# A change to a kernel

A Trainium2 kernel in raw Bass. Each change is traced through the code before it is run; then its result is given, and at the end why.

## The inputs

The reference program's inputs, by name, type and shape:

~~~text
x: float32 [4, 512, 512]
ctx_512: float32 [4, 512, 128]
L0_xattn_W0: float32 [8, 128, 64]
L0_xattn_a_self0: float32 [8, 64]
L0_xattn_a_neigh0: float32 [8, 64]
L0_xattn_b0: float32 [8, 64]
L0_xattn_W1: float32 [8, 512, 64]
L0_xattn_a_self1: float32 [8, 64]
L0_xattn_a_neigh1: float32 [8, 64]
L0_xattn_b1: float32 [8, 64]
L0_ffn_Wr: float32 [512, 1]
L0_ffn_br: float32 [1]
L0_ffn_W1: float32 [512, 2048]
L0_ffn_b1: float32 [2048]
L0_ffn_W2: float32 [2048, 512]
L0_ffn_b2: float32 [512]
L1_xattn_Wq: float32 [2048, 512]
L1_xattn_w_kc_q: float32 [16, 128, 384]
L1_xattn_w_kc_kv: float32 [16, 128, 128]
L1_xattn_W_qr: float32 [16, 384, 64]
L1_xattn_W_kr: float32 [16, 128, 64]
L1_xattn_Wo: float32 [512, 2048]
L1_ffn_SU_ug: float32 [512]
L1_ffn_SU_dp: float32 [2048]
L1_ffn_Wscale_ug: float32 [4096]
L1_ffn_Wscale_dp: float32 [512]
L1_ffn_W_up: float32 [2048, 512]
L1_ffn_W_gate: float32 [2048, 512]
L1_ffn_W_down: float32 [512, 2048]
~~~

## The kernel

This version passes the check below. Parts that the changes do not touch are left out, as marked.

~~~python
from contextlib import ExitStack
import concourse.bass as bass
from concourse import mybir
ALU = mybir.AluOpType
ACT = mybir.ActivationFunctionType
AX = mybir.AxisListType
F32 = mybir.dt.float32
P = 128
B, N, D = 4, 512, 512
NT = N // P
T = B * NT
KD = D // P
F_IN = 128
GH, GO = 8, 64
# ... lines 15 to 18 left out
XH, XR = 16, 64
# ... lines 20 to 24 left out
def layernorm_stats(dve, act, x_res, stats, mean_var, std, rstd, sems):
    stats_done, var_done, std_done, rstd_done = sems
    def on_vector(before=lambda t: None):
        for t in range(T):
            before(t)
            dve.bn_stats(stats[:, t, :], x_res[:, t, :]).then_inc(stats_done, 1)
        dve.wait_ge(stats_done, T)
        for t in range(T):
            dve.bn_aggr(mean_var[:, t, :], stats[:, t, :]).then_inc(stats_done, 1)
        dve.wait_ge(stats_done, 2 * T)
        dve.tensor_scalar(std[:, :], mean_var[:, :, 1], LN_EPS, None, ALU.add).then_inc(var_done, 1)
        dve.wait_ge(std_done, 1)
        dve.reciprocal(rstd[:, :], std[:, :]).then_inc(rstd_done, 1)
        dve.wait_ge(rstd_done, 1)
    def on_scalar():
        act.wait_ge(var_done, 1)
        act.activation(std[:, :], std[:, :], ACT.Sqrt).then_inc(std_done, 1)
    return on_vector, on_scalar
def gat_step(nc, sem, d, x_res, ident, ident_ready, ffn_w1, ffn_w2, ffn_loaded):
    with ExitStack() as ctx:
        sb = lambda name, shape: ctx.enter_context(nc.sbuf_tensor(name, shape, F32))
        ps = lambda name, shape: ctx.enter_context(nc.psum_tensor(name, shape, F32))
        mean_var = sb("g_mean_var", [P, T, 2])
        std, rstd = sb("g_std", [P, T]), sb("g_rstd", [P, T])
# ... lines 49 to 62 left out
        NA, NE = 4, 5
        base = sb("g_base", [P, NA, N])
        expo = sb("g_expo", [P, NE, N])
        neg_max, sums, rsums = sb("g_neg_max", [P, 8]), sb("g_sums", [P, 8]), sb("g_rsums", [P, 8])
        probs_t = sb("g_probs_t", [P, 2, NT, N])
        low, high = sb("g_low", [P, N]), sb("g_high", [P, N])
        product = low
        stats = high[:, 0:T * 6].rearrange("p (t s) -> p t s", t=T)
        neigh_ps = [ps(f"g_neigh_ps{i}", [P, N]) for i in range(2)]
        relu_ps = [ps(f"g_relu_ps{i}", [P, N]) for i in range(2)]
        turn_ps = [ps(f"g_turn_ps{i}", [P, N]) for i in range(2)]
# ... lines 74 to 76 left out
        ln_sems = [sem("g_stats_done"), sem("g_var_done"), sem("g_std_done"), sem("g_rstd_done")]
# ... lines 78 to 80 left out
        relu_ready, expo_ready, exp_done = sem("g_relu_ready"), sem("g_expo_ready"), sem("g_exp_done")
        rsum_ready, probs_ready = sem("g_rsum_ready"), sem("g_probs_ready")
        turned, turn_free = sem("g_turned"), sem("g_turn_free")
# ... lines 84 to 87 left out
        TILES = GH * NT
        L_USES = 1 + NT + TILES
        USES = 2 * L_USES + NT
        assert USES % 2 == 0
        LAG = 4
# ... lines 93 to 123 left out
        def _(pe):
# ... lines 125 to 127 left out
            with pe.Fori(0, B) as b:
# ... lines 129 to 135 left out
                for layer in range(2):
# ... lines 137 to 167 left out
                    def attend(h, ks):
# ... lines 169 to 174 left out
                        half = (h % 2) * GO
# ... lines 176 to 248 left out
        def _(dve):
# ... lines 250 to 269 left out
            with dve.Fori(0, B) as b:
                M_STEPS = 2 * NT + NT + 1 + NT
                for t in range(NT):
                    dve.tensor_scalar(mask[:, t, :], x_res[:, bass.ds(b * NT + t, 1), :].rearrange("p a c -> p (a c)"),
                                      mean_var[:, bass.ds(b * NT + t, 1), 0], rstd[:, bass.ds(b * NT + t, 1)],
                                      ALU.subtract, ALU.mult).then_inc(mask_step, 1)
# ... lines 276 to 283 left out
                dve.tensor_scalar(mask_max[:, :], row_min[:, :], MASK_VAL, None, ALU.mult).then_inc(mask_step, 1)
                dve.wait_ge(mask_step, b * M_STEPS + 3 * NT + 1)
                for t in range(NT):
                    dve.tensor_scalar(mask[:, t, :], mask[:, t, :], MASK_VAL, mask_max[:, t:t + 1],
                                      ALU.mult, ALU.subtract).then_inc(mask_step, 1)
                dve.tensor_copy(ctx_t[:, :, :], ctx_in[:, bass.ds(b, 1), :]).then_inc(ctx_ready, 1)
                for layer in range(2):
                    target = [hidden_t, last_t][layer]
                    u = use_of(layer, 0)
                    dve.wait_ge(turned, b * USES + u + 1)
# ... lines 294 to 296 left out
                    dve.tensor_copy(self_neigh[:, :, :], columns).then_inc(turn_free, 1)
                    def copy(k):
                        u = use_of(layer, 1 + k)
                        dve.wait_ge(turned, b * USES + u + 1)
                        if k < NT:
                            dve.tensor_copy(feat[:, k, :], turn_ps[u % 2][:, :]).then_inc(turn_free, 1)
# ... lines 303 to 307 left out
                        dve.tensor_copy(probs_t[:, g % 2, :, t * P:(t + 1) * P],
                                        turn_ps[u % 2][:, :].rearrange("p (k n) -> p k n", k=NT)
                                        ).then_inc(turn_free, 1)
# ... lines 311 to 323 left out
                    for i in range(TILES + NT + LAG):
# ... lines 325 to 334 left out
                        if 1 <= i <= TILES:
                            j = layer * TILES + i - 1
                            dve.wait_ge(exp_done, b * 2 * TILES + j + 1)
                            dve.reciprocal(rsums[:, j % 8:j % 8 + 1], sums[:, j % 8:j % 8 + 1]).then_inc(rsum_ready, 1)
                            dve.wait_ge(rsum_ready, b * 2 * TILES + j + 1)
                            dve.tensor_scalar(expo[:, j % NE, :], expo[:, j % NE, :], rsums[:, j % 8:j % 8 + 1], None,
                                              ALU.mult).then_inc(probs_ready, 1)
# ... lines 342 to 347 left out
                for t in range(NT):
                    u = use_of(2, t)
                    dve.wait_ge(turned, b * USES + u + 1)
                    x_tile = x_res[:, bass.ds(b * NT + t, 1), :].rearrange("p a c -> p (a c)")
                    dve.tensor_tensor(x_tile, x_tile, turn_ps[u % 2][:, :], ALU.add).then_inc(turn_free, 1)
class DownButterflies:
# ... lines 354 to 369 left out
    def step(self, pool, s, n):
# ... lines 371 to 379 left out
class DownWeights:
# ... lines 381 to 383 left out
        self.turned = sb("d_turned", [P, 2, self.K, D])
# ... lines 385 to 423 left out
    def scale_out(self, pool, g):
# ... lines 425 to 429 left out
        for k in self.group(g):
            pool.wait_ge(self.signed, k + 1)
            pool.tensor_tensor(self.mixed[:, k % self.K, :], self.mixed[:, k % self.K, :], self.scale[:, :],
                               ALU.mult).then_inc(self.scaled, 1)
def routed_ffn_step(nc, sem, d, x_res, ident, ffn_w1, ffn_w2, ffn_loaded, down_mixed):
    with ExitStack() as ctx:
        sb = lambda name, shape: ctx.enter_context(nc.sbuf_tensor(name, shape, F32))
        ps = lambda name, shape: ctx.enter_context(nc.psum_tensor(name, shape, F32))
        PT = 2 * NT
        KH = DFF // P
        stats, mean_var = sb("r_stats", [P, T, 6]), sb("r_mean_var", [P, T, 2])
        std, rstd = sb("r_std", [P, T]), sb("r_rstd", [P, T])
        wr_row, b2_row = sb("r_wr_row", [P, D]), sb("r_b2_row", [P, D])
        br, b1 = sb("r_br", [P, 1]), sb("r_b1", [P, KH])
        before, not_before = sb("r_before", [P, NT, N]), sb("r_not_before", [P, NT, N])
# ... lines 445 to 453 left out
        expo, weight = sb("r_expo", [P, PT]), sb("r_weight", [P, T])
# ... lines 455 to 462 left out
        turn_ps = [ps(f"r_turn_ps{i}", [P, N]) for i in range(2)]
        hidden_ps = [ps(f"r_hidden_ps{i}", [P, N]) for i in range(2)]
        loaded = sem("r_loaded")
        ln_sems = [sem("r_stats_done"), sem("r_var_done"), sem("r_std_done"), sem("r_rstd_done")]
        y_ready, dot_done, logit_ready = sem("r_y_ready"), sem("r_dot_done"), sem("r_logit_ready")
        row_filled, row_copied, max_ready = sem("r_row_filled"), sem("r_row_copied"), sem("r_max_ready")
        exp_done, count_done, rank_ready = sem("r_exp_done"), sem("r_count_done"), sem("r_rank_ready")
        chosen, total_filled, total_step = sem("r_chosen"), sem("r_total_filled"), sem("r_total_step")
        onehot_ready, gathered, fx_copied = sem("r_onehot_ready"), sem("r_gathered"), sem("r_fx_copied")
        turned, turn_copied, y_added = sem("r_turned"), sem("r_turn_copied"), sem("r_y_added")
# ... lines 473 to 488 left out
        def _(pool):
            for pair in range(2):
                for i in range(PT):
                    pool.wait_ge(y_ready, pair * PT + i + 1)
# ... lines 493 to 498 left out
        def _(pe):
            down_weights.matmuls(pe, 0)
            pe.wait_ge(loaded, 16 * LOADS)
            for pair in range(2):
# ... lines 503 to 512 left out
                pe.matmul(total_ps[:, 0:PT], ones[:, :], expo[:, :], start=True, stop=True).then_inc(total_filled, 1)
                pe.wait_ge(onehot_ready, PT * (pair + 1))
# ... lines 515 to 521 left out
                for half in range(2):
                    if pair:
                        pe.wait_ge(turn_copied, 2 * (pair - 1) + half + 1)
# ... lines 525 to 527 left out
                    last.then_inc(turned, 1)
# ... lines 529 to 548 left out
            for tile in range(T):
                pe.wait_ge(out_ready, tile // PT + 1)
# ... lines 551 to 555 left out
        def _(act):
            layernorm_stats(None, act, x_res, stats, mean_var, std, rstd, ln_sems)[1]()
            down_weights.sign(act, 0)
            for pair in range(2):
                act.wait_ge(max_ready, pair + 1)
                act.wait_ge(logit_ready, pair + 1)
                for g in range(2):
                    act.activation(expo[:, g * NT:(g + 1) * NT], logit[:, g * NT:(g + 1) * NT], ACT.Exp,
                                   bias=neg_max[:, g:g + 1]).then_inc(exp_done, 1)
# ... lines 565 to 572 left out
        def _(dve):
            layernorm_stats(dve, None, x_res, stats, mean_var, std, rstd, ln_sems)[0]()
            dve.wait_ge(loaded, 16 * LOADS)
            for pair in range(2):
                if pair:
                    dve.wait_ge(gathered, pair)
                    dve.wait_ge(y_added, pair * PT)
                for i in range(PT):
                    tile = pair * PT + i
                    dve.tensor_scalar(y[:, i, :], x_res[:, tile, :], mean_var[:, tile, 0:1], rstd[:, tile:tile + 1],
                                      ALU.subtract, ALU.mult).then_inc(y_ready, 1)
                for i in range(PT):
                    n = pair * PT + i
                    dve.wait_ge(y_ready, n + 1)
                    if i == 0 and pair:
                        dve.wait_ge(count_done, 2 * PT * pair)
                    if i >= 2:
                        dve.wait_ge(dot_done, n - 1)
                    dve.tensor_tensor_reduce(scratch[:, i % 2, :], y[:, i, :], wr_row[:, :], 1.0, 0.0,
                                             ALU.mult, ALU.add, dots[:, i:i + 1]).then_inc(dot_done, 1)
                dve.wait_ge(dot_done, PT * (pair + 1))
                if pair:
                    dve.wait_ge(exp_done, 2 * pair)
                    dve.wait_ge(row_filled, 2 * pair)
                    dve.wait_ge(onehot_ready, PT * pair)
# ... lines 598 to 613 left out
                dve.wait_ge(count_done, 2 * PT * (pair + 1))
                dve.tensor_tensor(rank[:, :], above[:, 0, :], above[:, 1, :], ALU.add).then_inc(rank_ready, 1)
                dve.wait_ge(rank_ready, pair + 1)
                if pair:
                    dve.wait_ge(turned, 2 * pair)
# ... lines 619 to 623 left out
                dve.wait_ge(exp_done, 2 * pair + 2)
                dve.tensor_tensor(expo[:, :], expo[:, :], picked[:, :], ALU.mult).then_inc(chosen, 1)
# ... lines 626 to 631 left out
                for g in range(2):
                    at = (2 * pair + g) * NT
# ... lines 634 to 639 left out
                for half in range(2):
                    dve.wait_ge(turned, 2 * pair + half + 1)
                    at = pair * PT + half * NT
# ... lines 643 to 649 left out
            for tile in range(T):
                dve.wait_ge(scattered, tile + 1)
                dve.scalar_tensor_tensor(x_res[:, tile, :], turn_ps[tile % 2][:, :], weight[:, tile:tile + 1],
                                         x_res[:, tile, :], ALU.mult, ALU.add).then_inc(x_updated, 1)
def cross_attention_step(nc, sem, d, x_res, ident):
    with ExitStack() as outer:
        keep = lambda name, shape: outer.enter_context(nc.sbuf_tensor(name, shape, F32))
        XP = XH // 2
        q_w = keep("x_q_w", [P, KD, XH * XR])
        o_w = keep("x_o_w", [P, XH, D])
        kr_w = keep("x_kr_w", [P, XH * XR])
        kv = keep("x_kv", [P, T, F_IN])
        kv_t = keep("x_kv_t", [P, B, N])
        with ExitStack() as ctx:
            sb = lambda name, shape: ctx.enter_context(nc.sbuf_tensor(name, shape, F32))
            ps = lambda name, shape: ctx.enter_context(nc.psum_tensor(name, shape, F32))
# ... lines 666 to 669 left out
            swapped, cos, sin = sb("x_swapped", [P, T, F_IN]), sb("x_cos", [P, NT, F_IN]), sb("x_sin", [P, NT, F_IN])
# ... lines 671 to 677 left out
            block = ctx.enter_context(nc.Block())
            AP_, QP, OP = 2, KD * 2, XH
            wo_v = d["wo"]
            @block.sync
            def _(sp):
# ... lines 683 to 685 left out
                for n in range(XH // 2):
                    if n >= 2:
                        sp.wait_ge(filled, AP_ + QP + 2 * n - 2)
                    at = 2 * (n % 2)
                    sp.dma_start(wo_t[:, at:at + 2, :], wo_v[:, 2 * n:2 * n + 2, :]).then_inc(o_loaded[n % 2], 16)
            @block.gpsimd
            def _(pool):
                steps = 0
                def step(ins):
# ... lines 695 to 699 left out
                for b in range(B):
                    at = slice(b * NT, (b + 1) * NT)
                    step(pool.tensor_tensor(kv[:, at, :], kv[:, at, :], cos[:, :, :], ALU.mult))
                    step(pool.tensor_tensor(swapped[:, at, :], swapped[:, at, :], sin[:, :, :], ALU.mult))
                    step(pool.tensor_tensor(kv[:, at, :], kv[:, at, :], swapped[:, at, :], ALU.add))
                pool.wait_ge(ctx_loaded, 16 * 10)
                pool.wait_ge(tables_loaded, 32)
                for b in range(B):
                    step(pool.tensor_tensor(kv_t[:, b, :], kv_t[:, b, :], cos_t[:, :], ALU.mult))
                    step(pool.tensor_tensor(swapped_t[:, b, :], swapped_t[:, b, :], sin_t[:, :], ALU.mult))
                    step(pool.tensor_tensor(kv_t[:, b, :], kv_t[:, b, :], swapped_t[:, b, :], ALU.add))
            @block.tensor
            def _(pe):
# ... lines 713 to 718 left out
                for half in range(AP_):
                    out = begin()
                    for i in range(8):
                        h = half * 8 + i
                        for c in range(KC):
                            last = pe.matmul(out[:, i * XR:(i + 1) * XR], kcq_t[:, c, h, :], wqr[:, c, h, :],
# ... lines 725 to 729 left out
                for c in range(KD):
                    for half in range(2):
                        out = begin()
                        for i in range(8):
                            h = half * 8 + i
                            last = pe.matmul(out[:, i * XR:(i + 1) * XR], wq[:, h, c * P:(c + 1) * P],
# ... lines 736 to 739 left out
                for h in range(XH):
# ... lines 741 to 745 left out
            def _(act):
                ctx_v = d["ctx"].rearrange("b (t p) f -> p (b t) f", p=P)
                H = F_IN // 2
                ctx_t_v = d["ctx_t"].rearrange("b f n -> f b n")
                for dst, src in ((kv[:, :, :], ctx_v), (swapped[:, :, 0:H], ctx_v[:, :, H:F_IN]),
                                 (swapped[:, :, H:F_IN], ctx_v[:, :, 0:H]), (cos[:, :, :], d["cos"]),
                                 (sin[:, :, :], d["sin"]), (kr_w[:, :].rearrange("p (h r) -> p h r", h=XH),
                                                            d["wkr"]),
                                 (kv_t[:, :, :], ctx_t_v),
                                 (kckv[:, :, :], d["kckv"])):
                    act.dma_start(dst, src).then_inc(ctx_loaded, 16)
                act.dma_start(cos_t[:, :], d["cos_t"]).then_inc(tables_loaded, 16)
                act.dma_start(sin_t[:, :], d["sin_t"]).then_inc(tables_loaded, 16)
                act.wait_ge(rope_step, 3 * B)
                act.dma_start(swapped_t[0:H, :, :], ctx_t_v[H:F_IN]).then_inc(ctx_loaded, 16)
                act.dma_start(swapped_t[H:F_IN, :, :], ctx_t_v[0:H]).then_inc(ctx_loaded, 16)
            @block.vector
            def _(dve):
                use = 0
                for half in range(AP_):
                    dve.wait_ge(filled, use + 1)
                    dve.tensor_copy(latent[:, half * 8:(half + 1) * 8, :], mm_ps[use % 4][:, :].rearrange(
                        "p (h r) -> p h r", h=8)).then_inc(copied, 1)
                    use += 1
                for c in range(KD):
                    for half in range(2):
                        dve.wait_ge(filled, use + 1)
                        dve.tensor_copy(q_w[:, c, half * N:(half + 1) * N], mm_ps[use % 4][:, :]).then_inc(copied, 1)
                        use += 1
                for h in range(XH):
                    dve.wait_ge(filled, use + 1)
# ... lines 777 to 783 stand in the diff
            NE = 4
# ... lines 785 to 844 stand in the diff
                            pe.wait_ge(probs_ready, b * TILES + n + 1)
                            for c in range(NT):
# ... lines 847 to 932 stand in the diff
        sb = lambda name, shape, dt=F32: ctx.enter_context(nc.sbuf_tensor(name, shape, dt))
        ps = lambda name, shape: ctx.enter_context(nc.psum_tensor(name, shape, F32))
        stats, mean_var = sb("f_stats", [P, T, 6]), sb("f_mean_var", [P, T, 2])
        std, rstd = sb("f_std", [P, T]), sb("f_rstd", [P, T])
        hadamard, su_up = sb("f_hadamard", [P, P]), sb("f_su_up", [P, KD])
        scales = sb("f_scales", [P, 2, KF])
        scale_now = sb("f_scale_now", [P, 2, 2])
        y, y_t, half_t = sb("f_y", [P, NT, D]), sb("f_y_t", [P, KD, N]), sb("f_half_t", [P, KD, N])
        mixed = [sb("f_mixed_high", [P, B, KD, N], F32R), sb("f_mixed_low", [P, B, KD, N], F32R)]
        WCOLS = 2 * KD * P + D
        raw = sb("f_raw", [P, 2, WCOLS])
        split = [sb("f_w_high", [P, 2, WCOLS], F32R), sb("f_w_low", [P, 2, WCOLS], F32R)]
        silu, z = sb("f_silu", [P, 2, N]), sb("f_z", [P, 2, N])
        z_split = [sb("f_z_high", [P, 2, N], F32R), sb("f_z_low", [P, 2, N], F32R)]
        turn_ps = [ps(f"f_turn_ps{i}", [P, N]) for i in range(2)]
        gate_ps = [ps(f"f_gate_ps{i}", [P, N]) for i in range(2)]
        up_ps = [ps(f"f_up_ps{i}", [P, N]) for i in range(2)]
        down_ps = [ps(f"f_down_ps{i}", [P, N]) for i in range(2)]
        HIGH, LOW = 0, 1
        PRODUCTS = ((HIGH, LOW), (LOW, HIGH), (HIGH, HIGH))
        small_loaded, scales_ready = sem("f_small_loaded"), sem("f_scales_ready")
        raw_loaded = [sem("f_raw_loaded0"), sem("f_raw_loaded1")]
        w_high, w_ready = sem("f_w_high"), sem("f_w_ready")
        ln_sems = [sem("f_stats_done"), sem("f_var_done"), sem("f_std_done"), sem("f_rstd_done")]
        y_ready, turned, y_copied = sem("f_y_ready"), sem("f_turned"), sem("f_y_copied")
        mix_step, mixed_filled = sem("f_mix_step"), sem("f_mixed_filled")
        mixed_high, mixed_ready = sem("f_mixed_high"), sem("f_mixed_ready")
        gate_filled, up_filled, silu_ready = sem("f_gate_filled"), sem("f_up_filled"), sem("f_silu_ready")
        z_ready, z_high, z_low = sem("f_z_ready"), sem("f_z_high"), sem("f_z_low")
        down_filled, down_free, stored = sem("f_down_filled"), sem("f_down_free"), sem("f_stored")
        block = ctx.enter_context(nc.Block())
        LOOPS = (KF - 2) // 2
        @block.sync
        def _(sp):
# ... lines 967 to 969 left out
            def load(g, i):
# ... lines 971 to 973 left out
                ug = d["up_gate"][:, g, :] if static else d["up_gate"][:, bass.ds(g, 1), :].rearrange(
                    "p a n -> p (a n)")
                dn = d["down"][:, g, :] if static else d["down"][:, bass.ds(g, 1), :].rearrange("p a n -> p (a n)")
# ... lines 977 to 980 left out
            with sp.Fori(0, LOOPS) as i:
# ... lines 982 to 984 left out
            for b in range(B):
                sp.wait_ge(down_free, ((KF - 1) * B + b + 1) * NT + 2)
                sp.dma_start(out_v[b], x_res[:, b * NT:(b + 1) * NT, :]).then_inc(stored, 16)
            sp.wait_ge(stored, 16 * B)
        @block.gpsimd
        def _(pool):
            def weights_low(g, i):
                pool.wait_ge(w_high, 3 * g + 3)
                third = WCOLS // 3
                for n in range(3):
                    cols = slice(n * third, (n + 1) * third)
                    last = pool.tensor_tensor(split[LOW][:, i, cols], raw[:, i, cols],
                                              split[HIGH][:, i, cols].bitcast(F32), ALU.subtract)
                last.then_inc(w_ready, 1)
            def chunk(g, i, more=True):
                for b in range(B):
                    s = g * B + b
                    pool.wait_ge(z_high, s + 1)
                    pool.tensor_tensor(z_split[LOW][:, b % 2, :], z[:, b % 2, :],
                                       z_split[HIGH][:, b % 2, :].bitcast(F32), ALU.subtract).then_inc(z_low, 1)
                    if b == 2 and more:
                        weights_low(g + 1, 1 - i)
            pool.sem_inc(z_low, 2)
            weights_low(0, 0)
            chunk(0, 0)
            with pool.Fori(0, LOOPS) as i:
# ... lines 1011 to 1014 left out
        def _(pe):
            def turns(b):
                pe.wait_ge(y_ready, b * NT + NT)
                for c in range(KD):
# ... lines 1019 to 1022 left out
                    for t in range(NT):
                        last = pe.transpose(turn_ps[c % 2][:, t * P:(t + 1) * P], y[:, t, c * P:(c + 1) * P],
                                            ident[:, :])
                    last.then_inc(turned, 1)
            def mix(b):
                pe.wait_ge(mix_step, b * 4 + 4)
                for c in range(KD):
# ... lines 1030 to 1033 left out
                    pe.matmul(turn_ps[c % 2][:, :], hadamard[:, :], y_t[:, c, :], start=True, stop=True
                              ).then_inc(mixed_filled, 1)
            def up_gate(g, i, b, first=False):
# ... lines 1037 to 1041 left out
                for which, (target, filled, free) in enumerate(((gate_ps, gate_filled, silu_ready),
# ... lines 1043 to 1045 left out
                    for c in range(KD):
                        at = (which * KD + c) * P
# ... lines 1048 to 1061 left out
            pe.sem_inc(down_filled, 2 * NT)
# ... lines 1063 to 1086 left out
        def _(act):
            def weights_high(g, i, loads):
# ... lines 1089 to 1092 left out
                for n in range(3):
                    cols = slice(n * third, (n + 1) * third)
                    act.activation(split[HIGH][:, i, cols], raw[:, i, cols], ACT.Copy).then_inc(w_high, 1)
            def turned_copies(b):
                for c in range(KD):
                    act.wait_ge(turned, b * KD + c + 1)
                    act.activation(y_t[:, c, :], turn_ps[c % 2][:, :], ACT.Copy, scale=su_up[:, c:c + 1]
                                   ).then_inc(y_copied, 1)
            def mixed_highs(b):
                for c in range(KD):
                    act.wait_ge(mixed_filled, b * KD + c + 1)
                    act.activation(mixed[HIGH][:, b, c, :], turn_ps[c % 2][:, :], ACT.Copy).then_inc(mixed_high, 1)
            def hidden(g, i, b):
# ... lines 1106 to 1114 left out
                act.activation(z_split[HIGH][:, b % 2, :], z[:, b % 2, :], ACT.Copy).then_inc(z_high, 1)
            act.sem_inc(silu_ready, 2)
            weights_high(0, 0, 1)
            layernorm_stats(None, act, x_res, stats, mean_var, std, rstd, ln_sems)[1]()
# ... lines 1119 to 1140 left out
        def _(dve):
            dve.sem_inc(z_ready, 2)
            dve.sem_inc(down_free, 2)
            layernorm_stats(dve, None, x_res, stats, mean_var, std, rstd, ln_sems)[0]()
# ... lines 1145 to 1147 left out
            def normed(b):
                if b:
                    dve.wait_ge(turned, b * KD)
                for t in range(NT):
                    tile = b * NT + t
                    dve.tensor_scalar(y[:, t, :], x_res[:, tile, :], mean_var[:, tile, 0:1], rstd[:, tile:tile + 1],
                                      ALU.subtract, ALU.mult).then_inc(y_ready, 1)
            def butterflies(b):
                dve.wait_ge(y_copied, b * KD + KD)
                done = b * 4
                for step, source, target in ((1, y_t, half_t), (2, half_t, y_t)):
# ... lines 1159 to 1161 left out
                    dve.tensor_tensor(t[:, :, 1], s[:, :, 0], s[:, :, 1], ALU.subtract).then_inc(mix_step, 1)
                    done += 2
                    dve.wait_ge(mix_step, done)
            def mixed_lows(b):
                for c in range(KD):
                    dve.wait_ge(mixed_high, b * KD + c + 1)
                    dve.tensor_tensor(mixed[LOW][:, b, c, :], turn_ps[c % 2][:, :],
                                      mixed[HIGH][:, b, c, :].bitcast(F32), ALU.subtract).then_inc(mixed_ready, 1)
            def hidden(g, i, b):
# ... lines 1171 to 1179 left out
                dve.scalar_tensor_tensor(z[:, b % 2, :], up_ps[b % 2][:, :], scale_now[:, i, 1:2], silu[:, b % 2, :],
                                         ALU.mult, ALU.mult).then_inc(z_ready, 1)
# ... lines 1182 to 1213 left out
def build(nc, a, out):
    with ExitStack() as ctx:
        sem = lambda name: ctx.enter_context(nc.semaphore(name))
        x_res = ctx.enter_context(nc.sbuf_tensor("x_res", [P, T, D], F32))
        ident = ctx.enter_context(nc.sbuf_tensor("ident", [P, P], F32))
# ... lines 1219 to 1221 left out
        with ExitStack() as ffn:
# ... lines 1223 to 1225 left out
            with nc.Block() as block:
                @block.sync
                def _(sp):
                    sp.dma_start(ident[:, :], a["ident"]).then_inc(ident_ready, 16)
# ... lines 1230 to 1240 left out
        cross_attention_step(nc, sem, dict(wq=a["wq"], kcq=a["kcq"], wqr=a["wqr"],
                                           wo=a["wo"], kckv=a["kckv"], wkr=a["wkr"],
                                           ctx=a["ctx_512"], ctx_t=a["ctx_t"], cos=a["cos"], sin=a["sin"],
                                           cos_t=a["cos_t"], sin_t=a["sin_t"]), x_res, ident)
        gated_ffn_step(nc, sem, dict(up_gate=a["up_gate"], down=down_mixed, hadamard=a["hadamard"],
                                     su_up=a["su_up"], up_scale=a["up_scale"], gate_scale=a["gate_scale"]),
                       x_res, ident, out)
# ... lines 1248 to 1305 left out
~~~

## The check

Each version is built for the chip and then run in the instruction-level simulator with its race detector on. The run must end, and the outputs must be finite and agree with the reference within bounds. A version can fail by a data race, a semaphore race, a deadlock, NaN or inf, wrong values, a read of memory that it has not written, or a refusal by the build. The simulator fills memory that was never written with NaN and refuses most reads of bytes that still belong to an earlier tile. The race detector takes semaphore waits and drains, with what follows from them, as order. Queue order serves between TensorE's matmuls and transposes, except in the row-tile case below; on another engine it does not order a compute instruction's write after an earlier compute instruction's read, whatever the distance. It also counts as data races, when nothing orders them, two engines on one PSUM bank and 32-partition quadrant, reads included; two matmuls from different row tiles of one tiling mode into one bank and quadrant; and two Pool instructions in which different Q7 cores both read or both write the same 16 partitions, the cores being counted from each operand's start partition. A wait on an engine's compute instruction covers its earlier compute instructions. Most reads of SBUF or PSUM bytes last written under another tensor's name are refused, padding included.

## Change 1, to the kernel above

~~~diff
--- before.py
+++ after.py
@@ -777,7 +777,8 @@
                     dve.tensor_copy(o_w[:, h, :], mm_ps[use % 4][:, :]).then_inc(copied, 1)
                     use += 1
         with ExitStack() as ctx:
-            sb = lambda name, shape: ctx.enter_context(nc.sbuf_tensor(name, shape, F32))
+            F32R = mybir.dt.float32r
+            sb = lambda name, shape, dt=F32: ctx.enter_context(nc.sbuf_tensor(name, shape, dt))
             ps = lambda name, shape: ctx.enter_context(nc.psum_tensor(name, shape, F32))
             stats, mean_var = sb("x_stats", [P, T, 6]), sb("x_mean_var", [P, T, 2])
             std, rstd = sb("x_std", [P, T]), sb("x_rstd", [P, T])
@@ -785,60 +786,77 @@
             expo = sb("x_expo", [P, NE, N])
             y_t = sb("x_y_t", [P, KD, N])
             kv_now = sb("x_kv_now", [P, NT, F_IN])
-            k_t, q_t = sb("x_k_t", [P, XP, N]), sb("x_q_t", [P, XP, N])
+            kv_split = [sb("x_kv_high", [P, NT, F_IN], F32R), sb("x_kv_low", [P, NT, F_IN], F32R)]
+            kq_split = [sb("x_kq_high", [P, 2, 2, N], F32R), sb("x_kq_low", [P, 2, 2, N], F32R)]
             neg_max, sums, rsums = sb("x_neg_max", [P, 8]), sb("x_sums", [P, 8]), sb("x_rsums", [P, 8])
-            probs_t = sb("x_probs_t", [P, 2, NT, N])
+            probs_split = [sb("x_probs_high", [P, 2, NT, N], F32R), sb("x_probs_low", [P, 2, NT, N], F32R)]
             latent_t = sb("x_latent_t", [P, XH, N])
             score_ps = [ps(f"x_score_ps{i}", [P, N]) for i in range(2)]
             turn_ps = [ps(f"x_turn_ps{i}", [P, N]) for i in range(2)]
             latent_ps = [ps(f"x_latent_ps{i}", [P, N]) for i in range(2)]
             project_ps = [ps(f"x_project_ps{i}", [P, N]) for i in range(2)]
+            HIGH, LOW = 0, 1
+            PRODUCTS = ((HIGH, LOW), (LOW, HIGH), (HIGH, HIGH))
             ln_sems = [sem("x_stats_done"), sem("x_var_done"), sem("x_std_done"), sem("x_rstd_done")]
-            y_ready, kv_ready = sem("x_y_ready"), sem("x_kv_ready")
-            turned, turn_free = sem("x_turned"), sem("x_turn_free")
+            y_ready, kv_ready, kv_high, kv_low = sem("x_y_ready"), sem("x_kv_ready"), sem("x_kv_high"), sem("x_kv_low")
+            turned, turn_high, turn_free = sem("x_turned"), sem("x_turn_high"), sem("x_turn_free")
             projected, project_free = sem("x_projected"), sem("x_project_free")
+            kq_high, kq_low = sem("x_kq_high"), sem("x_kq_low")
             scored, max_ready, exp_done = sem("x_scored"), sem("x_max_ready"), sem("x_exp_done")
             rsum_ready, probs_ready = sem("x_rsum_ready"), sem("x_probs_ready")
             latent_filled, latent_free = sem("x_latent_filled"), sem("x_latent_free")
             TILES = XH * NT
+            PT = 2 * NT
             USES = NT + TILES
             PUSES = 2 * XP + NT
             LAG = 3
+            OUT_AT = TILES + 2 * NT
             block = ctx.enter_context(nc.Block())
             @block.tensor
             def _(pe):
-                pe.sem_inc(latent_filled, 2)
-                with pe.Fori(0, B) as b:
-                    for t in range(NT):
-                        pe.wait_ge(turn_free, b * USES + t + 1)
-                        pe.wait_ge(y_ready, b * NT + t + 1)
-                        for c in range(KD):
-                            last = pe.transpose(turn_ps[t % 2][:, c * P:(c + 1) * P], expo[:, t, c * P:(c + 1) * P],
-                                                ident[:, :])
-                        last.then_inc(turned, 1)
-                    for n in range(2 * XP):
-                        pair = n % XP
-                        cols = slice(pair * 2 * XR, (pair + 1) * 2 * XR)
-                        pe.wait_ge(project_free, b * PUSES + n + 1)
-                        if n < XP:
-                            last = pe.matmul(project_ps[n % 2][:, :], kr_w[:, cols],
-                                             kv_t[:, bass.ds(b, 1), :].rearrange("p a n -> p (a n)"),
-                                             start=True, stop=True)
-                        else:
-                            if n == XP:
-                                pe.wait_ge(turn_free, b * USES + NT + 2)
-                            for c in range(KD):
-                                last = pe.matmul(project_ps[n % 2][:, :], q_w[:, c, cols], y_t[:, c, :],
-                                                 start=(c == 0), stop=(c == KD - 1))
-                        last.then_inc(projected, 1)
-                    pe.wait_ge(project_free, b * PUSES + 2 * XP + 2)
-                    for i in range(TILES + 2 * NT + 1):
+                def turn_y(b, t):
+                    pe.wait_ge(turn_free, b * USES + t + 1)
+                    pe.wait_ge(y_ready, b * NT + t + 1)
+                    for c in range(KD):
+                        last = pe.transpose(turn_ps[t % 2][:, c * P:(c + 1) * P], expo[:, t, c * P:(c + 1) * P],
+                                            ident[:, :])
+                    last.then_inc(turned, 1)
+                def keys(b, pair, count):
+                    pe.wait_ge(project_free, count + 1)
+                    pe.matmul(project_ps[0][:, :], kr_w[:, pair * P:(pair + 1) * P],
+                              kv_t[:, bass.ds(b, 1), :].rearrange("p a n -> p (a n)"), start=True, stop=True
+                              ).then_inc(projected, 1)
+                def queries(pair, c, count):
+                    if c == 0:
+                        pe.wait_ge(project_free, count + 1)
+                    q = pe.matmul(project_ps[1][:, :], q_w[:, c, pair * P:(pair + 1) * P], y_t[:, c, :],
+                                  start=(c == 0), stop=(c == KD - 1))
+                    if c == KD - 1:
+                        q.then_inc(projected, 1)
+                def first_pair(b, count):
+                    keys(b, 0, count)
+                    pe.wait_ge(turn_free, b * USES + NT + 2)
+                    for c in range(KD):
+                        queries(0, c, count + 1)
+                def graph(b, final):
+                    for i in range(OUT_AT):
                         if i < TILES:
                             h, t = i // NT, i % NT
                             half = slice((h % 2) * XR, (h % 2 + 1) * XR)
+                            if i % PT == 0:
+                                pe.wait_ge(kq_low, b * 2 * XP + 2 * (i // PT) + 2)
                             pe.wait_ge(exp_done, b * TILES + i + 1)
-                            pe.matmul(score_ps[i % 2][:, :], q_t[half, h // 2, t * P:(t + 1) * P],
-                                      k_t[half, h // 2, :], start=True, stop=True).then_inc(scored, 1)
+                            for n, (q, k) in enumerate(PRODUCTS):
+                                last = pe.matmul(score_ps[i % 2][:, :],
+                                                 kq_split[q][half, h // 2 % 2, 1, t * P:(t + 1) * P],
+                                                 kq_split[k][half, h // 2 % 2, 0, :], start=(n == 0), stop=(n == 2))
+                            last.then_inc(scored, 1)
+                            pair, step = i // PT + 1, i % PT
+                            if pair < XP:
+                                if step == 1:
+                                    keys(b, pair, b * PUSES + 2 * pair)
+                                if 2 <= step < 2 + KD:
+                                    queries(pair, step - 2, b * PUSES + 2 * pair + 1)
                         if 0 <= i - LAG < TILES:
                             n = i - LAG
                             pe.wait_ge(turn_free, b * USES + NT + n + 1)
@@ -847,86 +865,156 @@
                                 last = pe.transpose(turn_ps[n % 2][:, c * P:(c + 1) * P],
                                                     expo[:, n % NE, c * P:(c + 1) * P], ident[:, :])
                             last.then_inc(turned, 1)
-                        if i - 2 * NT >= 0 and i - 2 * NT < TILES:
+                        if i >= 2 * NT:
                             h, k = (i - 2 * NT) // NT, i % NT
                             if k == 0:
                                 pe.wait_ge(turn_free, b * USES + NT + h * NT + NT + 2)
                                 pe.wait_ge(latent_free, b * XH + h + 1)
-                                pe.wait_ge(kv_ready, b + 1)
-                            last = pe.matmul(latent_ps[h % 2][:, :], kv_now[:, k, :], probs_t[:, h % 2, k, :],
-                                             start=(k == 0), stop=(k == NT - 1))
+                                pe.wait_ge(kv_low, b + 1)
+                            for n, (w, p) in enumerate(PRODUCTS):
+                                last = pe.matmul(latent_ps[h % 2][:, :], kv_split[w][:, k, :],
+                                                 probs_split[p][:, h % 2, k, :], start=(k == 0 and n == 0),
+                                                 stop=(k == NT - 1 and n == 2))
                             if k == NT - 1:
                                 last.then_inc(latent_filled, 1)
+                        if not final and 0 <= i - TILES - LAG < NT:
+                            turn_y(b + 1, i - TILES - LAG)
+                    count = b * PUSES + 2 * XP
+                    if not final:
+                        first_pair(b + 1, count)
+                        count = count + 2
                     pe.wait_ge(latent_free, b * XH + XH + 2)
                     for t in range(NT):
-                        pe.wait_ge(project_free, b * PUSES + 2 * XP + t + 1)
+                        pe.wait_ge(project_free, count + t + 1)
                         for h in range(XH):
                             last = pe.matmul(project_ps[t % 2][:, :], latent_t[:, h, t * P:(t + 1) * P], o_w[:, h, :],
                                              start=(h == 0), stop=(h == XH - 1))
                         last.then_inc(projected, 1)
+                pe.sem_inc(latent_filled, 2)
+                for t in range(NT):
+                    turn_y(0, t)
+                first_pair(0, 0)
+                with pe.Fori(0, B - 1) as b:
+                    graph(b, final=False)
+                graph(B - 1, final=True)
             @block.scalar
             def _(act):
-                act.sem_inc(exp_done, 2)
-                act.sem_inc(turn_free, 2)
-                act.sem_inc(latent_free, 2)
-                layernorm_stats(None, act, x_res, stats, mean_var, std, rstd, ln_sems)[1]()
-                with act.Fori(0, B) as b:
-                    for t in range(NT):
-                        act.wait_ge(turned, b * USES + t + 1)
-                        act.activation(y_t[:, :, t * P:(t + 1) * P], turn_ps[t % 2][:, :].rearrange(
-                            "p (c n) -> p c n", c=KD), ACT.Copy).then_inc(turn_free, 1)
-                    for i in range(TILES + LAG + 2):
+                def kq_highs(count, parity, which):
+                    act.wait_ge(projected, count + 1)
+                    act.activation(kq_split[HIGH][:, parity, which, :], project_ps[which][:, :], ACT.Copy
+                                   ).then_inc(kq_high, 1)
+                def graph(b, final):
+                    act.wait_ge(turned, b * USES + NT)
+                    act.wait_ge(kv_ready, b + 1)
+                    act.wait_ge(latent_filled, b * XH + 2)
+                    act.activation(kv_split[HIGH][:, :, :], kv_now[:, :, :], ACT.Copy).then_inc(kv_high, 1)
+                    for i in range(OUT_AT + 1):
                         if i < TILES:
                             act.wait_ge(max_ready, b * TILES + i + 1)
                             act.activation(expo[:, i % NE, :], score_ps[i % 2][:, :], ACT.Exp,
                                            bias=neg_max[:, i % 8:i % 8 + 1], accum_out=sums[:, i % 8:i % 8 + 1]
                                            ).then_inc(exp_done, 1)
+                        pair, step = i // PT + 1, i % PT
+                        if pair < XP and step in (2, 6):
+                            kq_highs(b * PUSES + 2 * pair + (step == 6), pair % 2, int(step == 6))
                         n = i - LAG
                         if 0 <= n < TILES:
                             h, t = n // NT, n % NT
                             act.wait_ge(turned, b * USES + NT + n + 1)
                             if t == 0:
                                 act.wait_ge(latent_filled, b * XH + h + 1)
-                            act.activation(probs_t[:, h % 2, :, t * P:(t + 1) * P],
+                            act.activation(probs_split[HIGH][:, h % 2, :, t * P:(t + 1) * P],
                                            turn_ps[n % 2][:, :].rearrange("p (k n) -> p k n", k=NT), ACT.Copy
-                                           ).then_inc(turn_free, 1)
-                        if n >= 2 * NT and n % NT == 1 and n // NT - 2 < XH:
-                            h = n // NT - 2
+                                           ).then_inc(turn_high, 1)
+                        if i >= 3 * NT and i % NT == 0:
+                            h = i // NT - 3
                             act.wait_ge(latent_filled, b * XH + h + 1 + 2)
                             act.activation(latent_t[:, h, :], latent_ps[h % 2][:, :], ACT.Copy).then_inc(latent_free, 1)
-                    act.wait_ge(latent_filled, b * XH + XH + 2)
-                    act.activation(latent_t[:, XH - 1, :], latent_ps[(XH - 1) % 2][:, :], ACT.Copy
-                                   ).then_inc(latent_free, 1)
+                    if not final:
+                        for which in range(2):
+                            kq_highs(b * PUSES + 2 * XP + which, 0, which)
+                act.sem_inc(exp_done, 2)
+                act.sem_inc(latent_free, 2)
+                layernorm_stats(None, act, x_res, stats, mean_var, std, rstd, ln_sems)[1]()
+                for which in range(2):
+                    kq_highs(which, 0, which)
+                with act.Fori(0, B - 1) as b:
+                    graph(b, final=False)
+                graph(B - 1, final=True)
             @block.vector
             def _(dve):
-                dve.sem_inc(project_free, 2)
-                layernorm_stats(dve, None, x_res, stats, mean_var, std, rstd, ln_sems)[0]()
-                with dve.Fori(0, B) as b:
-                    for t in range(NT):
-                        dve.tensor_scalar(expo[:, t, :], x_res[:, bass.ds(b * NT + t, 1), :].rearrange("p a c -> p (a c)"),
-                                          mean_var[:, bass.ds(b * NT + t, 1), 0], rstd[:, bass.ds(b * NT + t, 1)],
-                                          ALU.subtract, ALU.mult).then_inc(y_ready, 1)
+                def normed(b, t):
+                    dve.tensor_scalar(expo[:, t, :], x_res[:, bass.ds(b * NT + t, 1), :].rearrange("p a c -> p (a c)"),
+                                      mean_var[:, bass.ds(b * NT + t, 1), 0], rstd[:, bass.ds(b * NT + t, 1)],
+                                      ALU.subtract, ALU.mult).then_inc(y_ready, 1)
+                def y_copy(b, t):
+                    dve.wait_ge(turned, b * USES + t + 1)
+                    dve.tensor_copy(y_t[:, :, t * P:(t + 1) * P], turn_ps[t % 2][:, :].rearrange(
+                        "p (c n) -> p c n", c=KD)).then_inc(turn_free, 1)
+                def kq_lows(count, parity, which):
+                    dve.wait_ge(kq_high, count + 1)
+                    dve.tensor_tensor(kq_split[LOW][:, parity, which, :], project_ps[which][:, :],
+                                      kq_split[HIGH][:, parity, which, :].bitcast(F32), ALU.subtract
+                                      ).then_inc(kq_low, 1)
+                    dve.sem_inc(project_free, 1)
+                def graph(b, final):
                     dve.tensor_copy(kv_now[:, :, :], kv[:, bass.ds(b * NT, NT), :]).then_inc(kv_ready, 1)
-                    for n in range(2 * XP):
-                        dve.wait_ge(projected, b * PUSES + n + 1)
-                        dve.tensor_copy([k_t, q_t][n // XP][:, n % XP, :], project_ps[n % 2][:, :]
-                                        ).then_inc(project_free, 1)
-                    for i in range(TILES + 1):
+                    for i in range(OUT_AT + 1):
                         if i < TILES:
                             dve.wait_ge(scored, b * TILES + i + 1)
                             dve.tensor_reduce(neg_max[:, i % 8:i % 8 + 1], score_ps[i % 2][:, :], AX.X, ALU.max,
                                               negate=True).then_inc(max_ready, 1)
-                        if i:
+                        if 1 <= i <= TILES:
                             n = i - 1
                             dve.wait_ge(exp_done, b * TILES + n + 1 + 2)
                             dve.reciprocal(rsums[:, n % 8:n % 8 + 1], sums[:, n % 8:n % 8 + 1]).then_inc(rsum_ready, 1)
                             dve.wait_ge(rsum_ready, b * TILES + n + 1)
                             dve.tensor_scalar(expo[:, n % NE, :], expo[:, n % NE, :], rsums[:, n % 8:n % 8 + 1], None,
                                               ALU.mult).then_inc(probs_ready, 1)
+                        if i == 1:
+                            dve.wait_ge(kv_high, b + 1)
+                            dve.tensor_tensor(kv_split[LOW][:, :, :], kv_now[:, :, :],
+                                              kv_split[HIGH][:, :, :].bitcast(F32), ALU.subtract).then_inc(kv_low, 1)
+                        pair, step = i // PT + 1, i % PT
+                        if pair < XP and step in (3, 6):
+                            which = int(step == 6)
+                            kq_lows(b * 2 * XP + 2 * pair + which, pair % 2, which)
+                        n = i - LAG - 1
+                        if 0 <= n < TILES:
+                            h, t = n // NT, n % NT
+                            at = slice(t * P, (t + 1) * P)
+                            dve.wait_ge(turn_high, b * TILES + n + 1)
+                            dve.tensor_tensor(probs_split[LOW][:, h % 2, :, at],
+                                              turn_ps[n % 2][:, :].rearrange("p (k n) -> p k n", k=NT),
+                                              probs_split[HIGH][:, h % 2, :, at].bitcast(F32), ALU.subtract
+                                              ).then_inc(turn_free, 1)
+                        if not final and 0 <= i - TILES < NT:
+                            t = i - TILES
+                            dve.wait_ge(turned, b * USES + USES - NT + t + 1)
+                            normed(b + 1, t)
+                        if not final and 0 <= i - TILES - LAG - 1 < NT:
+                            y_copy(b + 1, i - TILES - LAG - 1)
+                    count = b * PUSES + 2 * XP
+                    if not final:
+                        for which in range(2):
+                            kq_lows(b * 2 * XP + 2 * XP + which, 0, which)
+                        count = count + 2
                     for t in range(NT):
-                        dve.wait_ge(projected, b * PUSES + 2 * XP + t + 1)
+                        dve.wait_ge(projected, count + t + 1)
                         x_tile = x_res[:, bass.ds(b * NT + t, 1), :].rearrange("p a c -> p (a c)")
                         dve.tensor_tensor(x_tile, x_tile, project_ps[t % 2][:, :], ALU.add).then_inc(project_free, 1)
+                dve.sem_inc(turn_free, 2)
+                dve.sem_inc(project_free, 2)
+                layernorm_stats(dve, None, x_res, stats, mean_var, std, rstd, ln_sems)[0]()
+                for t in range(NT):
+                    normed(0, t)
+                for t in range(NT):
+                    y_copy(0, t)
+                for which in range(2):
+                    kq_lows(which, 0, which)
+                with dve.Fori(0, B - 1) as b:
+                    graph(b, final=False)
+                graph(B - 1, final=True)
 def gated_ffn_step(nc, sem, d, x_res, ident, out):
     F32R = mybir.dt.float32r
     with ExitStack() as ctx:
~~~

### Trace

1. The diff in order.
- `sb` gains a dtype, and F32R appears.
- `k_t`, `q_t` become `kq_split` (high/low, 2 parities, 2 kinds). `probs_t` becomes `probs_split`, and `kv_split` is new.
- PSUM keeps 8 tensors of one bank each. New semaphores are `kv_high`, `kv_low`, `turn_high`, `kq_high`, `kq_low`.
- PE: helpers `turn_y`, `keys`, `queries`, `first_pair`, `graph`. Products are threefold, and the next batch's turns and first pair come before this batch's output.
- ACT: high copies. The y copies leave it, with their `turned` waits.
- DVE: low subtractions, y copies, next batch's `normed`, and `dve.sem_inc(project_free, 1)` inside `kq_lows`.
- All three: `Fori(0, B - 1)` plus a static last graph.

2. Space. Outer bytes per partition: x_res 32768, ident 512, q_w 16384, o_w 32768, kr_w 4096, kv 8192, kv_t 8192 = 102912. Inner: LN 640, expo 8192, y_t 8192, kv_now 2048, kv_split 4096, kq_split 16384, row scalars 96, probs_split 32768, latent_t 32768 = 105184. The total is 208096 against about 212992 usable, so 4896 remain. Lines 1219 to 1221 are left out; nothing printed overfills it.

3. Operands. Each F32R tile is written as F32R by ACT or DVE before PE reads it, and both operands of each new product are F32R. In its kq and probs subtractions DVE takes one PSUM input (`project_ps` or `turn_ps`) and one SBUF input. Scores use 64 partitions as before. `score_ps[i % 2]` sees another row tile at i=4 after i=2, but `pe.wait_ge(exp_done, b * TILES + i + 1)` with the initial 2 requires tile 2's exp. The Trainium skill does not say that a 64-row float32r matmul is illegal.

4. Accumulation. Scores start at n=0 and stop at n=2. Latent starts only at k=0, n=0. The query group is spread over steps 2 to 5, alone in `project_ps[1]`. No open group loses its bits.

5. Turn banks. USES=68, initial 2. At n=0 PE waits `turn_free` 5, so three y copies are done; n=1 waits 6, all four. At i=67, `turn_y(b+1,0)` waits 69, meaning 67 frees, n=62 at DVE i=66. At i=70, t=3 waits 72, meaning 70 frees, `y_copy` 1 at DVE i=69. ACT reads first and DVE waits `turn_high`, so the two readers are ordered. No circular wait shows here.

6. Does `normed(b+1,t)` overwrite live expo? At i=64+t it waits `turned` 68b+65+t, exactly the transpose of n=60+t. ACT's next exp into those slots waits `turned` (b+1)*68+4 at graph start. `y_t` is rewritten after `turned` from PE instructions behind every query of batch b. Closed.

7. kv. DVE writes `kv_now`, ACT waits `kv_ready` and `latent_filled` 16b+2 (all earlier heads), and DVE waits `kv_high` at i=1. PE waits `kv_low` at i=8. The next `kv_now` write follows DVE waits on `projected`, which follow PE's `kv_low` wait.

8. probs and latent. Head h, t=0 in ACT waits `latent_filled` h+1, so head h-2 is consumed; DVE's low write follows through `turn_high`. PE's last head runs at i=68 to 71. ACT copies h=15 at i=72, inside `range(OUT_AT + 1)`. PE's `latent_free` 16b+18 covers all sixteen. A later `latent_t` write waits on the next batch's latent matmul, behind the output matmuls.

9. Projection counts. PUSES=20. `project_free` frees: first pair 2, pairs 1 to 7 make 16, next first pair 18, output 22. Batch 1 pair 1 keys wait 23, meaning 21 frees, output t=2, the last user of bank 0. Queries wait 24, meaning 22, t=3. `projected` for ACT is 23, matching. In the final graph, count is 76 after 62+14. Counts agree.

10. kq slots. Pair p writes parity p%2 while pair p-1 is scored. ACT waits `projected` from keys(p), issued behind all scores of p-2. PE waits `kq_low` 16b+2*(i//8)+2 before use. Safe.

11. Does `project_free` mean the bank has been read? The lines are `).then_inc(kq_low, 1)` on the subtraction and then a separate `dve.sem_inc(project_free, 1)`. The Trainium skill's PSUM page states that semaphore operations run on the sequencer, which waits only for dispatch of earlier engine instructions, so a trailing increment is not a completion signal. Nothing between the two lines waits on `kq_low`. Each consumer therefore needs another edge.

12. Consumers inside the graph. Keys(1) at i=1 follow PE's `kq_low` wait of 2 at i=0. Keys(7) at i=49 follow the wait of 14 at i=48, which covers pair 6. `first_pair(b+1)` follows the wait of 16 at i=56. All are closed by `kq_low`.

13. Output consumer, b=0, non-final. PE issues `first_pair(1)`, keys to bank 0 and queries to bank 1. ACT takes highs, and DVE runs `kq_lows(16, 0, 0)`: subtraction reading `project_ps[0]`, then `sem_inc`. PE next waits `latent_free` 18, an ACT increment from i=72, before the highs, so it says nothing of these DVE subtractions. Then `pe.wait_ge(project_free, count + t + 1)` with count 18, t=0 asks 19: initial 2 plus 17, and the seventeenth is that very `sem_inc`. No `kq_low` wait stands between. PE then writes `project_ps[0]` with `start=(h == 0)` while the subtraction may still be reading. At t=1 the wait of 20 is met by the second `sem_inc`, leaving bank 1 equally open.

14. Could a later wait close it? DVE's wait of `kq_high` 18 before the second subtraction comes from ACT and may already be met, and it comes after the first `sem_inc`. PE's next `kq_low` wait, 18, comes in graph(1), after the output matmuls. So the read of bank 0 and the overwrite have no completion edge. The same recurs for b=1 and 2. In the final graph, `kq_low` 64 at i=56 covers it.

15. Weighing. Arithmetic, capacity and wait cycles come out sound. The open pair is DVE's low subtraction against PE's output matmul on one bank, first met at the end of batch 0. The remaining doubt is whether the detector lets a standalone increment cover the engine instruction before it. By the stated sequencer behaviour it does not, and a data race is the forecast.

Verdict before the run: it fails with a data race (chance of passing: 36 in 100).

### Result

The version failed with a data race.

~~~text
PsumBankConflict: PSUM bank conflict (core 0): PE WRITE(x_project_ps0) and the earlier DVE READ(x_project_ps0) both use PSUM bank 6, partitions 0-31, and nothing orders them: the earlier instruction is DVE instruction #2093 and engine PE is only synchronized with DVE instructions through #2092.
Prior Instruction I-8796 : DVE TensorTensor wait:S[x_kq_high]>=R[DVE_tmp_8793] out=[dt.float32r@x_kq_low_set:[[2048, 128], [1, 512]]] in=[dt.float32@x_project_ps0_set:[[512, 128], [1, 512]], dt.float32@x_kq_high_set:[[2048, 128], [1, 512]]] op=AluOpType.subtract  update:S[x_kq_low]++1
Current Instruction I-5777 :  PE Matmult wait:S[x_project_free]>=R[PE_tmp_5774] out=[dt.float32@x_project_ps0_set:[[512, 128], [1, 512]]] in=[dt.float32@x_o_w_set:[[8192, 128], [1, 512]], dt.float32@x_latent_t_set:[[8192, 128], [1, 128]]] start_tensor_calc=True stop_tensor_calc=False tile_size=(128, 128) tile_position=(0, 0) 
~~~

## Trying a fix

Steps 11 and 13 found this. DVE #2093 (I-8796) reads `x_project_ps0`, bank 6, and updates only `x_kq_low`; PE's I-5777 waits on `x_project_free`, reaching DVE only through #2092. The increment must follow the subtraction's completion; waiting inside `kq_lows` covers both banks and every call.

~~~diff
--- before.py
+++ after.py
@@ -957,4 +957,5 @@
                                       kq_split[HIGH][:, parity, which, :].bitcast(F32), ALU.subtract
                                       ).then_inc(kq_low, 1)
+                    dve.wait_ge(kq_low, count + 1)
                     dve.sem_inc(project_free, 1)
                 def graph(b, final):
~~~

`kq_low` and `kq_high` share their numbering, so `count + 1` is reached exactly by the subtraction just issued, in all three call places. The wait needs nothing but DVE's own earlier work, hence no new cycle, and no increment or total changes. It also places `project_free` behind earlier output additions. Space is unchanged. The remaining risk is a second race hidden behind the first; recounting the other banks and slots found none. Chance of passing: 88 in 100.

The patched version passed the check.

The run confirms that the added wait on `kq_low` gives `project_free` a completion edge; it was not run on a chip. The patch cures the fault: PE cannot be released before the read ends. Moving the increment is one way and not the only one: a PE wait on `kq_low` for `b * 2 * XP + 2 * XP + 2` before the output matmuls of a non-final graph would order the same reads. It gives up a little freedom in DVE's queue, where the instructions after each low subtraction now wait for it to complete. Bank 1 is mended by the same line, though the message did not test it. The other printed `sem_inc` lines are opening credits and need no such wait.

## Why change 1 failed

The deciding rule is from the Trainium skill's PSUM page: semaphore operations run on the sequencer, which waits for earlier engine instructions to be dispatched, not completed. Before the change, `project_free` was attached to the `tensor_copy` that read the bank, so its count meant a finished read.

A chip can be harmed too: that page gives a hardware error and wrong data for such a collision. Not run on a chip.

The trace in hindsight. The forecast was right. Step 13 decided it, with step 11's rule. Recounted: 208096 bytes, the waits 19 and 20, `kq_low` 16, 18 and 64, and `project_free` 23 and 24 all hold. The result settles step 15's doubt: the detector does not let a standalone `sem_inc` cover the engine instruction before it when no wait or drain of that engine between the two covers that instruction. The patched version settles for builder and simulator that the 64-partition float32r scores of step 3 are accepted and that the unseen allocations of step 2 fit.

To carry over. When a change gives an instruction's completion increment to a new semaphore and signals the old one with a separate `sem_inc`, check each waiter on the old semaphore for another completion edge, above all where the buffer passes to a different user, such as the output matmuls after the prefetched pair.
